# DLRM tower with a three-layer interaction network in raw Bass: reuse of the PSUM product buffer zD in the five-engine pipeline

A Trainium2 kernel in raw Bass, reviewed for correctness before it was run.

## The reference

~~~python
import numpy as np
import jax
import jax.numpy as jnp
def _softmax(x, axis=-1):
    return jax.nn.softmax(x, axis=axis)
def _gelu(x):
    return jax.nn.gelu(x, approximate=True)
def _silu(x):
    return jax.nn.silu(x)
def _sigmoid(x):
    return jax.nn.sigmoid(x)
def _layernorm(x, axis=-1, eps=1e-05):
    m = jnp.mean(x, axis=axis, keepdims=True)
    v = jnp.var(x, axis=axis, keepdims=True)
    return (x - m) / jnp.sqrt(v + eps)
def _scatter_add(tgt, idx, src, axis=0):
    return tgt.at[idx].add(src)
def _segment_sum(src, seg, n):
    return jax.ops.segment_sum(src, seg, n)
kernel_name = 'mk_dlrm_tower_d1_rec_r8_4650ed'
def setup_inputs(seed: int=0):
    np.random.seed(seed)
    _w = jnp.asarray
    def _rec_inputs():
        import jax
        import jax.numpy as jnp
        _tk = jax.random.key(seed)
        dense_ctx = jax.random.normal(jax.random.fold_in(_tk, 190), (2048, 16), jnp.float32)
        ids = jnp.stack([jax.random.randint(jax.random.fold_in(_tk, 200 + f), (2048,), 0, v, jnp.int32) for f, v in enumerate([125000, 1000, 1000, 125000, 125000, 1000, 1250, 1250, 1250, 12500, 1250, 1250, 12500, 1000, 125000, 12500, 12500, 1250, 125000, 1000, 1000, 12500, 1000, 125000, 1250, 1000, 125000, 1000, 12500, 125000, 12500, 125000, 12500, 12500, 125000, 12500, 125000, 12500, 1000])], axis=1)
        tbl_0 = 0.05 * jax.random.normal(jax.random.fold_in(_tk, 500 + 0), (125000, 16), jnp.float32)
        tbl_1 = 0.05 * jax.random.normal(jax.random.fold_in(_tk, 500 + 1), (1000, 16), jnp.float32)
        tbl_2 = 0.05 * jax.random.normal(jax.random.fold_in(_tk, 500 + 2), (1000, 16), jnp.float32)
        tbl_3 = 0.05 * jax.random.normal(jax.random.fold_in(_tk, 500 + 3), (125000, 16), jnp.float32)
        tbl_4 = 0.05 * jax.random.normal(jax.random.fold_in(_tk, 500 + 4), (125000, 16), jnp.float32)
        tbl_5 = 0.05 * jax.random.normal(jax.random.fold_in(_tk, 500 + 5), (1000, 16), jnp.float32)
        tbl_6 = 0.05 * jax.random.normal(jax.random.fold_in(_tk, 500 + 6), (1250, 16), jnp.float32)
        tbl_7 = 0.05 * jax.random.normal(jax.random.fold_in(_tk, 500 + 7), (1250, 16), jnp.float32)
        tbl_8 = 0.05 * jax.random.normal(jax.random.fold_in(_tk, 500 + 8), (1250, 16), jnp.float32)
        tbl_9 = 0.05 * jax.random.normal(jax.random.fold_in(_tk, 500 + 9), (12500, 16), jnp.float32)
        tbl_10 = 0.05 * jax.random.normal(jax.random.fold_in(_tk, 500 + 10), (1250, 16), jnp.float32)
        tbl_11 = 0.05 * jax.random.normal(jax.random.fold_in(_tk, 500 + 11), (1250, 16), jnp.float32)
        tbl_12 = 0.05 * jax.random.normal(jax.random.fold_in(_tk, 500 + 12), (12500, 16), jnp.float32)
        tbl_13 = 0.05 * jax.random.normal(jax.random.fold_in(_tk, 500 + 13), (1000, 16), jnp.float32)
        tbl_14 = 0.05 * jax.random.normal(jax.random.fold_in(_tk, 500 + 14), (125000, 16), jnp.float32)
        tbl_15 = 0.05 * jax.random.normal(jax.random.fold_in(_tk, 500 + 15), (12500, 16), jnp.float32)
        tbl_16 = 0.05 * jax.random.normal(jax.random.fold_in(_tk, 500 + 16), (12500, 16), jnp.float32)
        tbl_17 = 0.05 * jax.random.normal(jax.random.fold_in(_tk, 500 + 17), (1250, 16), jnp.float32)
        tbl_18 = 0.05 * jax.random.normal(jax.random.fold_in(_tk, 500 + 18), (125000, 16), jnp.float32)
        tbl_19 = 0.05 * jax.random.normal(jax.random.fold_in(_tk, 500 + 19), (1000, 16), jnp.float32)
        tbl_20 = 0.05 * jax.random.normal(jax.random.fold_in(_tk, 500 + 20), (1000, 16), jnp.float32)
        tbl_21 = 0.05 * jax.random.normal(jax.random.fold_in(_tk, 500 + 21), (12500, 16), jnp.float32)
        tbl_22 = 0.05 * jax.random.normal(jax.random.fold_in(_tk, 500 + 22), (1000, 16), jnp.float32)
        tbl_23 = 0.05 * jax.random.normal(jax.random.fold_in(_tk, 500 + 23), (125000, 16), jnp.float32)
        tbl_24 = 0.05 * jax.random.normal(jax.random.fold_in(_tk, 500 + 24), (1250, 16), jnp.float32)
        tbl_25 = 0.05 * jax.random.normal(jax.random.fold_in(_tk, 500 + 25), (1000, 16), jnp.float32)
        tbl_26 = 0.05 * jax.random.normal(jax.random.fold_in(_tk, 500 + 26), (125000, 16), jnp.float32)
        tbl_27 = 0.05 * jax.random.normal(jax.random.fold_in(_tk, 500 + 27), (1000, 16), jnp.float32)
        tbl_28 = 0.05 * jax.random.normal(jax.random.fold_in(_tk, 500 + 28), (12500, 16), jnp.float32)
        tbl_29 = 0.05 * jax.random.normal(jax.random.fold_in(_tk, 500 + 29), (125000, 16), jnp.float32)
        tbl_30 = 0.05 * jax.random.normal(jax.random.fold_in(_tk, 500 + 30), (12500, 16), jnp.float32)
        tbl_31 = 0.05 * jax.random.normal(jax.random.fold_in(_tk, 500 + 31), (125000, 16), jnp.float32)
        tbl_32 = 0.05 * jax.random.normal(jax.random.fold_in(_tk, 500 + 32), (12500, 16), jnp.float32)
        tbl_33 = 0.05 * jax.random.normal(jax.random.fold_in(_tk, 500 + 33), (12500, 16), jnp.float32)
        tbl_34 = 0.05 * jax.random.normal(jax.random.fold_in(_tk, 500 + 34), (125000, 16), jnp.float32)
        tbl_35 = 0.05 * jax.random.normal(jax.random.fold_in(_tk, 500 + 35), (12500, 16), jnp.float32)
        tbl_36 = 0.05 * jax.random.normal(jax.random.fold_in(_tk, 500 + 36), (125000, 16), jnp.float32)
        tbl_37 = 0.05 * jax.random.normal(jax.random.fold_in(_tk, 500 + 37), (12500, 16), jnp.float32)
        tbl_38 = 0.05 * jax.random.normal(jax.random.fold_in(_tk, 500 + 38), (1000, 16), jnp.float32)
        _rk = jax.random.fold_in(_tk, 7)
        W_top1 = 0.0606339 * jax.random.normal(jax.random.fold_in(_tk, 801), (272, 512), jnp.float32)
        W_top2 = 0.0441942 * jax.random.normal(jax.random.fold_in(_tk, 802), (512, 256), jnp.float32)
        W_top3 = 0.0625 * jax.random.normal(jax.random.fold_in(_tk, 803), (256, 1), jnp.float32)
        b_top1 = jnp.zeros((512,), jnp.float32)
        b_top2 = jnp.zeros((256,), jnp.float32)
        return (dense_ctx, ids, tbl_0, tbl_1, tbl_2, tbl_3, tbl_4, tbl_5, tbl_6, tbl_7, tbl_8, tbl_9, tbl_10, tbl_11, tbl_12, tbl_13, tbl_14, tbl_15, tbl_16, tbl_17, tbl_18, tbl_19, tbl_20, tbl_21, tbl_22, tbl_23, tbl_24, tbl_25, tbl_26, tbl_27, tbl_28, tbl_29, tbl_30, tbl_31, tbl_32, tbl_33, tbl_34, tbl_35, tbl_36, tbl_37, tbl_38, W_top1, b_top1, W_top2, b_top2, W_top3)
    dense_ctx, ids, tbl_0, tbl_1, tbl_2, tbl_3, tbl_4, tbl_5, tbl_6, tbl_7, tbl_8, tbl_9, tbl_10, tbl_11, tbl_12, tbl_13, tbl_14, tbl_15, tbl_16, tbl_17, tbl_18, tbl_19, tbl_20, tbl_21, tbl_22, tbl_23, tbl_24, tbl_25, tbl_26, tbl_27, tbl_28, tbl_29, tbl_30, tbl_31, tbl_32, tbl_33, tbl_34, tbl_35, tbl_36, tbl_37, tbl_38, W_top1, b_top1, W_top2, b_top2, W_top3 = _rec_inputs()
    def _L0_rec_setup():
        import jax, jax.numpy as jnp
        import numpy as np
        B, F0, D = (256, 39, 16)
        LAYER_SIZES = [128, 128, 128]
        key = jax.random.key(seed)
        ks = jax.random.split(key, 1 + 2 * len(LAYER_SIZES))
        inputs = jax.random.normal(ks[0], (B, F0, D), dtype=jnp.float32)
        out = {'inputs': inputs}
        field_nums = [F0]
        for i, size in enumerate(LAYER_SIZES):
            fk = field_nums[-1]
            fan_in = F0 * fk
            scale = np.sqrt(2.0 / (fan_in + size)).astype(np.float32)
            out[f'w{i}'] = jax.random.normal(ks[1 + 2 * i], (F0, fk, size), dtype=jnp.float32) * scale
            out[f'b{i}'] = jnp.zeros((size,), dtype=jnp.float32)
            field_nums.append(size // 2)
        return out
    _L0_rec_all = _L0_rec_setup()
    _L0_rec_in = {k: v for k, v in _L0_rec_all.items() if k in ('w0', 'w1', 'w2', 'b0', 'b1', 'b2')}
    del _L0_rec_all
    return {'dense_ctx': dense_ctx, 'ids': ids, 'tbl_0': tbl_0, 'tbl_1': tbl_1, 'tbl_2': tbl_2, 'tbl_3': tbl_3, 'tbl_4': tbl_4, 'tbl_5': tbl_5, 'tbl_6': tbl_6, 'tbl_7': tbl_7, 'tbl_8': tbl_8, 'tbl_9': tbl_9, 'tbl_10': tbl_10, 'tbl_11': tbl_11, 'tbl_12': tbl_12, 'tbl_13': tbl_13, 'tbl_14': tbl_14, 'tbl_15': tbl_15, 'tbl_16': tbl_16, 'tbl_17': tbl_17, 'tbl_18': tbl_18, 'tbl_19': tbl_19, 'tbl_20': tbl_20, 'tbl_21': tbl_21, 'tbl_22': tbl_22, 'tbl_23': tbl_23, 'tbl_24': tbl_24, 'tbl_25': tbl_25, 'tbl_26': tbl_26, 'tbl_27': tbl_27, 'tbl_28': tbl_28, 'tbl_29': tbl_29, 'tbl_30': tbl_30, 'tbl_31': tbl_31, 'tbl_32': tbl_32, 'tbl_33': tbl_33, 'tbl_34': tbl_34, 'tbl_35': tbl_35, 'tbl_36': tbl_36, 'tbl_37': tbl_37, 'tbl_38': tbl_38, 'W_top1': W_top1, 'b_top1': b_top1, 'W_top2': W_top2, 'b_top2': b_top2, 'W_top3': W_top3, 'L0_rec_w0': _L0_rec_in['w0'], 'L0_rec_w1': _L0_rec_in['w1'], 'L0_rec_w2': _L0_rec_in['w2'], 'L0_rec_b0': _L0_rec_in['b0'], 'L0_rec_b1': _L0_rec_in['b1'], 'L0_rec_b2': _L0_rec_in['b2']}
def reference(dense_ctx, ids, tbl_0, tbl_1, tbl_2, tbl_3, tbl_4, tbl_5, tbl_6, tbl_7, tbl_8, tbl_9, tbl_10, tbl_11, tbl_12, tbl_13, tbl_14, tbl_15, tbl_16, tbl_17, tbl_18, tbl_19, tbl_20, tbl_21, tbl_22, tbl_23, tbl_24, tbl_25, tbl_26, tbl_27, tbl_28, tbl_29, tbl_30, tbl_31, tbl_32, tbl_33, tbl_34, tbl_35, tbl_36, tbl_37, tbl_38, W_top1, b_top1, W_top2, b_top2, W_top3, L0_rec_w0, L0_rec_w1, L0_rec_w2, L0_rec_b0, L0_rec_b1, L0_rec_b2):
    import jax
    import jax.numpy as jnp
    def _L0_rec_ref(inputs, w0, w1, w2, b0, b1, b2):
        import jax, jax.numpy as jnp
        import numpy as np
        B, F0, D = (256, 39, 16)
        LAYER_SIZES = [128, 128, 128]
        x0 = inputs
        xk = inputs
        params = [(w0, b0), (w1, b1), (w2, b2)]
        n_layers = len(params)
        direct = []
        for idx, (W, b) in enumerate(params):
            z = jnp.einsum('bhd,bkd,hks->bsd', x0, xk, W) + b[None, :, None]
            z = jax.nn.relu(z)
            if idx != n_layers - 1:
                half = z.shape[1] // 2
                xk = z[:, :half, :]
                direct.append(z[:, half:, :])
            else:
                direct.append(z)
        logit = jnp.sum(jnp.concatenate(direct, axis=1), axis=-1)
        return logit
    e = jnp.stack([tbl_0[ids[:, 0]], tbl_1[ids[:, 1]], tbl_2[ids[:, 2]], tbl_3[ids[:, 3]], tbl_4[ids[:, 4]], tbl_5[ids[:, 5]], tbl_6[ids[:, 6]], tbl_7[ids[:, 7]], tbl_8[ids[:, 8]], tbl_9[ids[:, 9]], tbl_10[ids[:, 10]], tbl_11[ids[:, 11]], tbl_12[ids[:, 12]], tbl_13[ids[:, 13]], tbl_14[ids[:, 14]], tbl_15[ids[:, 15]], tbl_16[ids[:, 16]], tbl_17[ids[:, 17]], tbl_18[ids[:, 18]], tbl_19[ids[:, 19]], tbl_20[ids[:, 20]], tbl_21[ids[:, 21]], tbl_22[ids[:, 22]], tbl_23[ids[:, 23]], tbl_24[ids[:, 24]], tbl_25[ids[:, 25]], tbl_26[ids[:, 26]], tbl_27[ids[:, 27]], tbl_28[ids[:, 28]], tbl_29[ids[:, 29]], tbl_30[ids[:, 30]], tbl_31[ids[:, 31]], tbl_32[ids[:, 32]], tbl_33[ids[:, 33]], tbl_34[ids[:, 34]], tbl_35[ids[:, 35]], tbl_36[ids[:, 36]], tbl_37[ids[:, 37]], tbl_38[ids[:, 38]]], axis=1)
    z = _L0_rec_ref(e, L0_rec_w0, L0_rec_w1, L0_rec_w2, L0_rec_b0, L0_rec_b1, L0_rec_b2)
    z = z.reshape(z.shape[0], -1)
    h = jnp.concatenate([z, dense_ctx], axis=1)
    h = jnp.maximum(h @ W_top1 + b_top1, 0.0)
    h = jnp.maximum(h @ W_top2 + b_top2, 0.0)
    y = h @ W_top3
    return y
_drawn_inputs = setup_inputs
def setup_inputs(seed=0):
    import zlib
    import numpy as np
    out = dict(_drawn_inputs(seed))
    spreads = {'b_top1': (0.0, 2.0),
     'b_top2': (0.0, 2.0),
     'L0_rec_b0': (0.0, 0.341),
     'L0_rec_b1': (0.0, 0.538),
     'L0_rec_b2': (0.0, 0.8)}
    factors = {'tbl_0': 8.0,
     'tbl_1': 8.0,
     'tbl_2': 8.0,
     'tbl_3': 8.0,
     'tbl_4': 8.0,
     'tbl_5': 8.0,
     'tbl_6': 8.0,
     'tbl_7': 8.0,
     'tbl_8': 8.0,
     'tbl_9': 8.0,
     'tbl_10': 8.0,
     'tbl_11': 8.0,
     'tbl_12': 8.0,
     'tbl_13': 8.0,
     'tbl_14': 8.0,
     'tbl_15': 8.0,
     'tbl_16': 8.0,
     'tbl_17': 8.0,
     'tbl_18': 8.0,
     'tbl_19': 8.0,
     'tbl_20': 8.0,
     'tbl_21': 8.0,
     'tbl_22': 8.0,
     'tbl_23': 8.0,
     'tbl_24': 8.0,
     'tbl_25': 8.0,
     'tbl_26': 8.0,
     'tbl_27': 8.0,
     'tbl_28': 8.0,
     'tbl_29': 8.0,
     'tbl_30': 8.0,
     'tbl_31': 8.0,
     'tbl_32': 8.0,
     'tbl_33': 8.0,
     'tbl_34': 8.0,
     'tbl_35': 8.0,
     'tbl_36': 8.0,
     'tbl_37': 8.0,
     'tbl_38': 8.0,
     'L0_rec_w0': 8.0,
     'L0_rec_w1': 6.243,
     'L0_rec_w2': 4.797,
     'dense_ctx': 8.0}
    for name, (base, spread) in spreads.items():
        noise = np.random.default_rng([zlib.crc32(name.encode()), seed]).standard_normal(out[name].shape)
        drawn = base * np.exp(spread * noise) if base else spread * noise
        out[name] = jnp.asarray(drawn.astype(out[name].dtype))
    for name, factor in factors.items():
        out[name] = (out[name] * factor).astype(out[name].dtype)
    return out
~~~

## The kernel before

This version failed with a data race:

~~~text
RaceCondition: Single-core race (core 0)
WRITE(zD) without proper synchronization with prior op READ(zD) which is DVE instruction #31, but this WRITE is only synchronized with DVE instructions through #29.
Prior Instruction I-2772 : DVE TensorTensor wait:S[s_hiD]>=1 out=[dt.float32r@loD_set:[[2048, 128], [1, 1024]]] in=[dt.float32@zD_set:[[1024, 128], [1, 1024]], dt.float32@hiD_set:[[2048, 128], [1, 1024]]] op=AluOpType.subtract  update:S[s_loD]++1
Current Instruction I-2774 : DVE TensorTensor wait:S[s_hiD]>=1 out=[dt.float32@zD_set:[[1024, 128], [1, 1024]]] in=[dt.float32@bcA_set+4096:[[10240, 128], [1, 1024]], dt.float32@xk1_set:[[512, 128], [0, 2], [1, 512]]] op=AluOpType.mult  update:S[s_mulD]++1
~~~

~~~python
from contextlib import ExitStack
import concourse.bass as bass
from concourse import mybir
F32 = mybir.dt.float32
F32R = mybir.dt.float32r
I32 = mybir.dt.int32
ALU = mybir.AluOpType
ACT = mybir.ActivationFunctionType
P = 128
FIELDS = 39
D = 16
BATCH = 2048
HALF = 64
BLOCKS = BATCH // P
CHUNK = 512
DPC = CHUNK // P
STEPS = D // DPC
BCOLS = D * P
PITCH = BATCH * D + 1024
TILES = 20
SHIFTS = 3
TILES0 = 7
ROWS0 = SHIFTS * FIELDS
LAST0 = 2 * FIELDS
PAIRS = [("F", 0), ("P", 0), ("D", 0), ("P", 1), ("D", 1), ("P", 2), ("D", 2), ("P", 3), ("D", 3), ("F", 1)]
PAIRS0 = [("P", 0), ("F", 0), ("P", 1), ("F", 1)]
LOW_AFTER = {3: 0, 5: 1, 7: 2, 9: 3}
ORDER = [0, 2, 1, 4, 3, 6, 5, 7, 8, 9]
ORDER0 = [1, 3, 0, 2]
PER_STEP = {"F": 6, "D": 8, "P": 10}
AHEAD = {"F": 2, "D": 0, "P": 2}
BEFORE = {
    "F": {1: 0, 0: 2, 2: 4},
    "D": {1: 0, 0: 4, 2: 4},
    "P": {1: 0, 0: 4, 2: 6},
}
RF, RPZ, RPH, RPL, RDH, RDL = 3, 2, 4, 2, 2, 2
DOUBLE = 5
EARLY = 18
def build(nc, ins, y_out):
    x0_dram = nc.dram_tensor("x0_scratch", [2 * FIELDS, PITCH], F32).ap()
    w0c_dram = nc.dram_tensor("w0_columns_twice", [FIELDS, 2 * FIELDS, P], F32).ap()
    w0r_dram = nc.dram_tensor("w0_rows_twice", [2 * FIELDS, FIELDS, P], F32).ap()
    with ExitStack() as ctx:
        def sb(name, shape, dt=F32):
            return ctx.enter_context(nc.sbuf_tensor(name, shape, dt))
        def ps(name, shape):
            return ctx.enter_context(nc.psum_tensor(name, shape, F32))
        def sem(name):
            return ctx.enter_context(nc.semaphore(name))
        bcA = sb("bcA", [P, 2, 2 * DOUBLE, CHUNK])
        bcB = sb("bcB", [P, TILES - 2 * DOUBLE, CHUNK])
        rot = sb("rot", [ROWS0, TILES0, CHUNK])
        rep = sb("rep", [ROWS0, CHUNK])
        zF = sb("zF", [P, RF, 2, CHUNK])
        zP = sb("zP", [P, RPZ, 2, CHUNK])
        hiP = sb("hiP", [P, RPH, 2, CHUNK], F32R)
        loP = sb("loP", [P, RPL, 2, CHUNK], F32R)
        hiD = sb("hiD", [P, RDH, 2, CHUNK], F32R)
        loD = sb("loD", [P, RDL, 2, CHUNK], F32R)
        n_f, n_r = 3 + 4 + 4, 4 + 16 + 16
        wF = sb("wF", [P, n_f, P])
        wH = sb("wH", [P, n_r, P], F32R)
        wL = sb("wL", [P, n_r, P], F32R)
        columns = sb("columns", [P, 11])
        bias, bt1, bt2, wt3 = columns[:, 0:3], columns[:, 3:7], columns[:, 7:9], columns[:, 9:11]
        ids_sb = sb("ids_sb", [P, FIELDS], I32)
        emb = sb("emb", [P, FIELDS, D])
        dense = sb("dense", [P, D])
        ident = sb("ident", [P, P])
        x0T = sb("x0T", [FIELDS, 2, CHUNK])
        denseT = sb("denseT", [D, P])
        sum01 = sb("sum01", [P, CHUNK])
        sum2 = sb("sum2", [P, CHUNK])
        dir01 = sb("dir01", [P, CHUNK])
        dir2 = sb("dir2", [P, CHUNK])
        zsum = sb("zsum", [P, 2, P])
        wt1 = sb("wt1", [P, 2, 512])
        wt1d = sb("wt1d", [D, 512])
        wt2 = sb("wt2", [P, 4, 256])
        h1 = sb("h1", [P, 4, P])
        h2 = sb("h2", [P, 2, P])
        y_sb = sb("y_sb", [1, P])
        acc = ps("acc", [P, 2, CHUNK])
        xk1 = ps("xk1", [P, CHUNK])
        xk2 = ps("xk2", [P, CHUNK])
        repP = ps("repP", [P, CHUNK])
        zD = ps("zD", [P, 2, CHUNK])
        misc = ps("misc", [P, CHUNK])
        stage = bcA[:, :, :, :].rearrange("p a t n -> p (a t n)")
        raw1 = stage[:, 0:TILES * P].rearrange("p (t s) -> p t s", s=P)
        raw2 = stage[:, TILES * P:2 * TILES * P].rearrange("p (t s) -> p t s", s=P)
        o = 2 * TILES * P
        symA = stage[:ROWS0, o:o + TILES0 * P].rearrange("p (t s) -> p t s", s=P)
        symB = stage[:ROWS0, o + TILES0 * P:o + 2 * TILES0 * P].rearrange("p (t s) -> p t s", s=P)
        s_w0c = sem("s_w0_columns_twice")
        s_w0r = sem("s_w0_rows_twice")
        s_sym = sem("s_sym_in")
        s_raw = sem("s_raw_in")
        s_small = sem("s_small_in")
        s_edge = sem("s_edge_zeroed")
        s_added = sem("s_sym_added")
        s_wh = sem("s_weights_hi")
        s_wl = sem("s_weights_split")
        s_id0 = sem("s_ident_zeroed")
        s_id = sem("s_ident_ready")
        s_ids = sem("s_ids_in")
        s_gather = sem("s_gathered")
        s_tr = sem("s_transposed")
        s_trout = sem("s_transposes_read")
        s_x0w = [sem(f"s_x0_written{g}") for g in range(STEPS)]
        s_dense = sem("s_dense_in")
        s_rot = sem("s_rot_in")
        s_rep = sem("s_rep_in_psum")
        s_bcA = [sem(f"s_bcA_in{p}") for p in range(2)]
        s_bcB = [sem(f"s_bcB_in{p}") for p in range(2)]
        s_mulF = sem("s_mulF")
        s_mulP = sem("s_mulP")
        s_mulD = sem("s_mulD")
        s_hiP = sem("s_hiP")
        s_hiD = sem("s_hiD")
        s_loP = sem("s_loP")
        s_loD = sem("s_loD")
        s_usedF = sem("s_usedF")
        s_usedP = sem("s_usedP")
        s_usedD = sem("s_usedD")
        s_out = sem("s_acc_read")
        s_xk1 = sem("s_xk1_ready")
        s_xk2 = sem("s_xk2_ready")
        s_add01 = sem("s_dir01_added")
        s_add2 = sem("s_dir2_added")
        s_half01 = sem("s_sum01_halved")
        s_half2 = sem("s_sum2_halved")
        s_z01 = sem("s_zsum01_ready")
        s_z2 = sem("s_zsum2_ready")
        s_top = sem("s_top_psum")
        s_topr = sem("s_top_read")
        s_y = sem("s_y_out")
        class Step:
            def __init__(self, b, k, tail=False):
                self.b, self.k, self.tail = b, k, tail
            def n(self, kind, layer, i):
                cut = AHEAD[kind] if self.tail and layer == 2 else 0
                return AHEAD[kind] + PER_STEP[kind] * self.k + BEFORE[kind][layer] + i - cut
            def count(self, kind, local):
                return PER_STEP[kind] * STEPS * self.b + local
            def stage(self, layer):
                return 1 + 3 * self.k + {1: 0, 0: 1, 2: 2}[layer] - (1 if self.tail and layer == 2 else 0)
            def steps(self):
                return self.b * STEPS + self.k
        class Ahead(Step):
            def __init__(self):
                super().__init__(0, 0)
            def n(self, kind, layer, i):
                return i
            def stage(self, layer):
                return 0
            def steps(self):
                return -1
        def wait_count(eng, s, value):
            if isinstance(value, int) and value <= 0:
                return
            eng.wait_ge(s, value)
        def multiplied(st, layer, pos):
            kind, i = pairs_of(layer)[pos]
            return {"F": s_mulF, "D": s_mulD, "P": s_mulP}[kind], st.count(kind, st.n(kind, layer, i) + 1)
        def in_registers(eng, *values):
            return [v if isinstance(v, int) else eng.to_reg(v) for v in values]
        def pairs_of(layer):
            return PAIRS0 if layer == 0 else PAIRS
        def tiles_of(layer, pos):
            return 1 if layer == 0 and pos == 3 else 2
        def rows_of(layer, pos):
            return P if layer else (LAST0 if pos == 3 else ROWS0)
        def bc_pair(st, pos):
            if pos < DOUBLE:
                return bcA[:, st.k % 2, 2 * pos:2 * pos + 2, :]
            q = pos - DOUBLE
            return bcB[:, 2 * q:2 * q + 2, :]
        def weight(layer, pos, j):
            kind, i = pairs_of(layer)[pos]
            if kind == "F":
                return kind, {0: 0, 1: 3, 2: 7}[layer] + 2 * i + j
            before = sum(x != "F" for x, _ in pairs_of(layer)[:pos])
            return kind, {0: 0, 1: 4, 2: 20}[layer] + 2 * before + j
        def weights_of(layer):
            rows = P if layer else ROWS0
            raw = (symA, raw1, raw2)[layer]
            for pos in range(len(pairs_of(layer))):
                kind, w = weight(layer, pos, 0)
                tiles = tiles_of(layer, pos)
                yield kind, raw[:, 2 * pos:2 * pos + tiles, :], slice(w, w + tiles), rows
        def run(engine, body):
            body(0)
            with engine.Fori(1, BLOCKS - 1) as b:
                body(b)
            body(BLOCKS - 1)
        def first(b):
            return isinstance(b, int) and b == 0
        def last(b):
            return isinstance(b, int) and b == BLOCKS - 1
        def is_tail(b, k):
            return last(b) and k == STEPS - 1
        block = ctx.enter_context(nc.Block())
        @block.sync
        def _(sp):
            def load_ids(b):
                sp.dma_start(ids_sb[:, :], ins["ids"][bass.ds(b * P, P), :]).then_inc(s_ids, 16)
            def load_dense(b):
                sp.dma_start(dense[:, :], ins["dense_ctx"][bass.ds(b * P, P), :]).then_inc(s_dense, 16)
            def x0_rows(row, col, dims):
                return bass.AP(tensor=x0_dram.tensor, offset=col + row * PITCH, ap=dims)
            def load_rot(b, k):
                col = b * BCOLS + k * CHUNK
                for j in range(SHIFTS):
                    sp.dma_start(rot[j * FIELDS:(j + 1) * FIELDS, :, :],
                                 x0_rows(j, col, [[PITCH, FIELDS], [SHIFTS * PITCH, TILES0], [1, CHUNK]])
                                 ).then_inc(s_rot, 16)
                for j in range(SHIFTS):
                    sp.dma_start(rep[j * FIELDS:(j + 1) * FIELDS, :],
                                 x0_rows(0, col, [[PITCH, FIELDS], [1, CHUNK]])).then_inc(s_rot, 16)
            def load_bcA(b, k):
                col = b * BCOLS + k * CHUNK
                for h in range(2):
                    sp.dma_start(bcA[h * HALF:(h + 1) * HALF, k % 2, :, :],
                                 x0_rows(h, col, [[0, HALF], [2 * PITCH, 2 * DOUBLE], [1, CHUNK]])
                                 ).then_inc(s_bcA[k % 2], 16)
            def load_bcB(b, k, part):
                lo, hi = [(DOUBLE, 7), (7, 10)][part]
                col = b * BCOLS + k * CHUNK
                for h in range(2):
                    sp.dma_start(bcB[h * HALF:(h + 1) * HALF, 2 * (lo - DOUBLE):2 * (hi - DOUBLE), :],
                                 x0_rows(4 * lo + h, col, [[0, HALF], [2 * PITCH, 2 * (hi - lo)], [1, CHUNK]])
                                 ).then_inc(s_bcB[part], 16)
            def write_x0(b, g):
                col = b * BCOLS + g * CHUNK
                for twice in range(2):
                    sp.dma_start(x0_dram[twice * FIELDS:(twice + 1) * FIELDS, bass.ds(col, CHUNK)],
                                 x0T[:, g % 2, :]).then_inc(s_x0w[g], 16)
            load_ids(0)
            w0 = ins["L0_rec_w0"]
            for twice in range(2):
                sp.dma_start(w0c_dram[:, twice * FIELDS:(twice + 1) * FIELDS, :], w0).then_inc(s_w0c, 16)
                sp.dma_start(w0r_dram[twice * FIELDS:(twice + 1) * FIELDS, :, :], w0).then_inc(s_w0r, 16)
            for layer, raw in ((1, raw1), (2, raw2)):
                w = ins[f"L0_rec_w{layer}"].rearrange("h k s -> (h k) s")
                sp.dma_start(raw[:, 0:TILES - 1, :],
                             w[0:(TILES - 1) * P, :].rearrange("(t p) s -> p t s", p=P)).then_inc(s_raw, 16)
                sp.dma_start(raw[0:HALF, TILES - 1, :], w[(TILES - 1) * P:FIELDS * HALF, :]).then_inc(s_raw, 16)
            sp.wait_ge(s_w0c, 32)
            sp.wait_ge(s_w0r, 32)
            for j in range(SHIFTS):
                sp.dma_start(symA[j * FIELDS:(j + 1) * FIELDS, :, :],
                             bass.AP(tensor=w0c_dram.tensor, offset=j * P,
                                     ap=[[(2 * FIELDS + 1) * P, FIELDS], [SHIFTS * P, TILES0], [1, P]])
                             ).then_inc(s_sym, 16)
                sp.dma_start(symB[j * FIELDS:(j + 1) * FIELDS, :, :],
                             bass.AP(tensor=w0r_dram.tensor, offset=j * FIELDS * P,
                                     ap=[[(FIELDS + 1) * P, FIELDS], [SHIFTS * FIELDS * P, TILES0], [1, P]])
                             ).then_inc(s_sym, 16)
            sp.dma_start(columns[:, :], ins["columns"]).then_inc(s_small, 16)
            sp.dma_start(wt1[:, :, :], ins["W_top1"][0:2 * P, :].rearrange("(t p) n -> p t n", p=P)).then_inc(s_small, 16)
            sp.dma_start(wt1d[:, :], ins["W_top1"][2 * P:2 * P + D, :]).then_inc(s_small, 16)
            sp.dma_start(wt2[:, :, :], ins["W_top2"].rearrange("(t p) n -> p t n", p=P)).then_inc(s_small, 16)
            for g in range(STEPS):
                sp.wait_ge(s_trout, g + 1)
                write_x0(0, g)
                if g == 0:
                    sp.wait_ge(s_x0w[0], 32)
                    load_rot(0, 0)
            sp.wait_ge(s_gather, 16 * FIELDS)
            load_ids(1)
            sp.wait_ge(s_wl, 3)
            load_bcA(0, 0)
            load_bcB(0, 0, 0)
            load_bcB(0, 0, 1)
            sp.wait_ge(s_mulF, 2)
            sp.wait_ge(s_x0w[1], 32)
            load_rot(0, 1)
            def body(b):
                for k in range(STEPS):
                    st = Step(b, k, is_tail(b, k))
                    nb, nk = (b, k + 1) if k < STEPS - 1 else (b + 1, 0)
                    rb, rk = (b, k + 2) if k < STEPS - 2 else (b + 1, k - 2)
                    if not is_tail(b, k):
                        s, v = multiplied(st, 2, DOUBLE - 1)
                        used, written = in_registers(sp, v - PER_STEP[PAIRS[DOUBLE - 1][0]], 32 * nb + 32)
                        wait_count(sp, s, used)
                        sp.wait_ge(s_x0w[nk], written)
                        load_bcA(nb, nk)
                    if k == 0:
                        wait_count(sp, s_tr, 5 * b + 4)
                        load_dense(b)
                    if k == 1 and not first(b):
                        sp.wait_ge(s_topr, 3 * b)
                        sp.dma_start(y_out[bass.ds(b * P - P, P), :].rearrange("n a -> a n"), y_sb[:, :]).then_inc(s_y, 16)
                    if k == 2 and not last(b):
                        sp.wait_ge(s_gather, (16 * FIELDS) * b + 2 * 16 * FIELDS)
                        load_ids(b + 2)
                        for g in range(STEPS):
                            sp.wait_ge(s_trout, 5 * b + 4 + g + 1)
                            write_x0(b + 1, g)
                    if not (last(b) and k >= STEPS - 2):
                        used, written = in_registers(sp, st.count("F", st.n("F", 0, 1) + 1), 32 * rb + 32)
                        sp.wait_ge(s_mulF, used)
                        sp.wait_ge(s_x0w[rk], written)
                        load_rot(rb, rk)
                    if not is_tail(b, k):
                        sp.wait_ge(*multiplied(st, 2, 6))
                        load_bcB(nb, nk, 0)
                        sp.wait_ge(*multiplied(st, 2, 9))
                        load_bcB(nb, nk, 1)
            run(sp, body)
            sp.wait_ge(s_topr, 3 * BLOCKS)
            sp.dma_start(y_out[BATCH - P:BATCH, :].rearrange("n a -> a n"), y_sb[:, :]).then_inc(s_y, 16)
            sp.wait_ge(s_y, 16 * BLOCKS)
        @block.gpsimd
        def _(pool):
            nc.gpsimd.memset(ident[:, :], 0.0).then_inc(s_id0, 1)
            pool.wait_ge(s_id0, 1)
            nc.gpsimd.affine_select(out=ident[:, :], in_=ident[:, :], compare_op=ALU.not_equal, fill=1.0, base=0,
                                    pattern=[[-1, P]], channel_multiplier=1).then_inc(s_id, 1)
            def gather(field):
                pool.indirect_dma_start(emb[:, field, :], None, ins[f"tbl_{field}"][:, :],
                                        bass.IndirectOffsetOnAxis(ap=ids_sb[:, field:field + 1], axis=0)
                                        ).then_inc(s_gather, 16)
            def low(st, layer, i):
                n = st.n("P", layer, i)
                rows = P if layer else ROWS0
                pool.wait_ge(s_hiP, st.count("P", n + 1))
                wait_count(pool, s_usedP, st.count("P", n + 1 - RPL))
                nc.gpsimd.tensor_tensor(loP[:rows, n % RPL, :, :], zP[:rows, n % RPZ, :, :],
                                        hiP[:rows, n % RPH, :, :].bitcast(F32), ALU.subtract).then_inc(s_loP, 1)
            def finish2(b):
                pool.wait_ge(s_out, 12 * b + 13 - (1 if last(b) else 0))
                pool.wait_ge(s_add2, 3 * b + 2)
                nc.gpsimd.tensor_tensor(sum2[:, :], sum2[:, :], dir2[:, :], ALU.add).then_inc(s_add2, 1)
                pool.wait_ge(s_add2, 3 * b + 3)
                nc.gpsimd.tensor_tensor(sum2[:, 0:2 * P], sum2[:, 0:2 * P], sum2[:, 2 * P:4 * P],
                                        ALU.add).then_inc(s_half2, 1)
                pool.wait_ge(s_half2, b + 1)
                nc.gpsimd.tensor_tensor(zsum[:, 1, :], sum2[:, 0:P], sum2[:, P:2 * P], ALU.add).then_inc(s_z2, 1)
            pool.wait_ge(s_ids, 16)
            for f in range(FIELDS):
                gather(f)
            for i in range(2):
                low(Ahead(), 0, i)
            def body(b):
                late = [] if last(b) else list(range(0 if first(b) else EARLY, FIELDS))
                early = [] if last(b) else list(range(EARLY))
                def gathers(k, s):
                    todo, q, slots = (late, s + 10 * k, 20) if k < 2 else (early, s + 10 * (k - 2) - 2, 18)
                    fields = [] if q < 0 else todo[q * len(todo) // slots:(q + 1) * len(todo) // slots]
                    if first(b) and k == 0 and s == 0:
                        pool.wait_ge(s_ids, 32)
                        pool.wait_ge(s_tr, 4)
                    for f in fields:
                        gather(f)
                for k in range(STEPS):
                    st = Step(b, k, is_tail(b, k))
                    for i in range(4):
                        if k == 2 and i == 2 and not last(b):
                            pool.wait_ge(s_ids, 16 * b + 48)
                            pool.wait_ge(s_tr, 5 * b + 8)
                        low(st, 1, i)
                        gathers(k, i)
                        if i == 0 and k == 0 and not first(b):
                            finish2(b - 1)
                        if i == 0 and k >= 2:
                            pool.wait_ge(s_out, 12 * b + st.stage(1))
                            pool.wait_ge(s_add2, 3 * b + k - 2) if k == 3 else wait_count(pool, s_add2, 3 * b)
                            nc.gpsimd.tensor_tensor(sum2[:, :], sum2[:, :], dir2[:, :], ALU.add).then_inc(s_add2, 1)
                    if not is_tail(b, k):
                        for i in range(2):
                            low(st, 0, i)
                            gathers(k, 4 + i)
                    if k > 0:
                        pool.wait_ge(s_out, 12 * b + st.stage(1) + 1)
                        wait_count(pool, s_add01, 3 * b + k - 1)
                        nc.gpsimd.tensor_tensor(sum01[:, :], sum01[:, :], dir01[:, :], ALU.add).then_inc(s_add01, 1)
                    if k == STEPS - 1:
                        pool.wait_ge(s_add01, 3 * b + 3)
                        nc.gpsimd.tensor_tensor(sum01[:, 0:2 * P], sum01[:, 0:2 * P], sum01[:, 2 * P:4 * P],
                                                ALU.add).then_inc(s_half01, 1)
                        pool.wait_ge(s_half01, b + 1)
                        nc.gpsimd.tensor_tensor(zsum[:, 0, :], sum01[:, 0:P], sum01[:, P:2 * P],
                                                ALU.add).then_inc(s_z01, 1)
                    for i in range(4):
                        low(st, 2, i)
                        gathers(k, 6 + i)
            run(pool, body)
            finish2(BLOCKS - 1)
        @block.scalar
        def _(act):
            act.wait_ge(s_added, 1)
            def split_weights(layer):
                for kind, raw, w, rows in weights_of(layer):
                    dst = (wF if kind == "F" else wH)[:rows, w, :]
                    a = nc.scalar.activation(dst, raw, ACT.Copy)
                a.then_inc(s_wh, 1)
            split_weights(0)
            act.wait_ge(s_raw, 64)
            act.wait_ge(s_edge, 1)
            split_weights(1)
            split_weights(2)
            def high(st, layer, kind, i):
                n = st.n(kind, layer, i)
                rows = P if layer else ROWS0
                if kind == "P":
                    act.wait_ge(s_mulP, st.count("P", n + 1))
                    wait_count(act, s_usedP, st.count("P", n + 1 - RPH))
                    nc.scalar.activation(hiP[:rows, n % RPH, :, :], zP[:rows, n % RPZ, :, :],
                                         ACT.Copy).then_inc(s_hiP, 1)
                else:
                    act.wait_ge(s_mulD, st.count("D", n + 1))
                    wait_count(act, s_usedD, st.count("D", n + 1 - RDH))
                    nc.scalar.activation(hiD[:, n % RDH, :, :], zD[:, :, :], ACT.Copy).then_inc(s_hiD, 1)
            def maps(st, layer, b, k):
                n = st.stage(layer)
                kind, i = pairs_of(layer)[(ORDER if layer else ORDER0)[-1]]
                act.wait_ge({"F": s_usedF, "D": s_usedD, "P": s_usedP}[kind], st.count(kind, st.n(kind, layer, i) + 1))
                src = acc[:, n % 2, :]
                if layer < 2:
                    xk, ready = ((xk1, s_xk1), (xk2, s_xk2))[layer]
                    for h in range(2):
                        nc.scalar.activation(xk[h * HALF:(h + 1) * HALF, :], src[0:HALF, :], ACT.Relu,
                                             bias=bias[0:HALF, layer:layer + 1]).then_inc(ready, 1)
                    wait_count(act, s_z01, b) if k == 0 else wait_count(act, s_add01, 3 * b + k - 1)
                    dst = sum01 if k == 0 else dir01
                    nc.scalar.activation(dst[layer * HALF:(layer + 1) * HALF, :], src[HALF:P, :], ACT.Relu,
                                         bias=bias[HALF:P, layer:layer + 1]).then_inc(s_out, 1)
                else:
                    wait_count(act, s_z2, b) if k == 0 else wait_count(act, s_add2, 3 * b + k - 1)
                    dst = sum2 if k == 0 else dir2
                    nc.scalar.activation(dst[:, :], src, ACT.Relu, bias=bias[:, 2:3]).then_inc(s_out, 1)
            def rep_to_psum(c):
                act.wait_ge(s_rot, 96 * c + 96)
                nc.scalar.activation(repP[:ROWS0, :], rep[:, :], ACT.Copy).then_inc(s_rep, 1)
            def transposed(b, g, n):
                act.wait_ge(s_tr, n)
                wait_count(act, s_x0w[(g - 2) % STEPS], 32 * b + (32 if g >= 2 else 0))
                nc.scalar.activation(x0T[:, g % 2, :], misc[:FIELDS, :], ACT.Copy).then_inc(s_trout, 1)
            for g in range(STEPS):
                transposed(0, g, g + 1)
            rep_to_psum(0)
            act.wait_ge(s_small, 64)
            for i in range(2):
                high(Ahead(), 0, "P", i)
            maps(Ahead(), 0, 0, 0)
            def relu_top(dst, n, b_col):
                for m in range(n):
                    a = nc.scalar.activation(dst[:, m, :], misc[:, m * P:(m + 1) * P], ACT.Relu,
                                             bias=b_col[:, m:m + 1])
                return a
            def body(b):
                for k in range(STEPS):
                    st = Step(b, k, is_tail(b, k))
                    for pos, (kind, i) in enumerate(PAIRS):
                        if kind == "F":
                            continue
                        high(st, 1, kind, i)
                        if (kind, i) == ("P", 0) and not (first(b) and k == 0):
                            before = Step(b, k - 1) if k else Step(b - 1, STEPS - 1)
                            maps(before, 2, before.b, before.k)
                        if (kind, i) == ("P", 0) and k == 1 and not first(b):
                            act.wait_ge(s_top, 3 * b)
                            wait_count(act, s_y, 16 * b - 16)
                            nc.scalar.activation(y_sb[:, :], misc[0:1, 0:P], ACT.Copy).then_inc(s_topr, 1)
                        if (kind, i) == ("P", 1) and not is_tail(b, k):
                            rep_to_psum(st.steps() + 1)
                        if kind == "P" and k == 2 and not last(b):
                            transposed(b + 1, i, 5 * b + 4 + i + 1)
                    if not is_tail(b, k):
                        for i in range(2):
                            high(st, 0, "P", i)
                    maps(st, 1, b, k)
                    if k == 0 and not first(b):
                        act.wait_ge(s_top, 3 * b - 2)
                        relu_top(h1, 4, bt1).then_inc(s_topr, 1)
                    if k == 2:
                        act.wait_ge(s_tr, 5 * b + (5 if last(b) else 9))
                        wait_count(act, s_top, 3 * b - 2)
                        nc.scalar.activation(denseT[:, :], misc[:D, 0:P], ACT.Copy).then_inc(s_trout, 1)
                    for pos, (kind, i) in enumerate(PAIRS):
                        if kind == "F":
                            continue
                        high(st, 2, kind, i)
                        if (kind, i) == ("P", 0) and not is_tail(b, k):
                            nb, nk = (b, k + 1) if k < STEPS - 1 else (b + 1, 0)
                            maps(st, 0, nb, nk)
                            if k == 0 and not first(b):
                                act.wait_ge(s_top, 3 * b - 1)
                                relu_top(h2, 2, bt2).then_inc(s_topr, 1)
            run(act, body)
            maps(Step(BLOCKS - 1, STEPS - 1, True), 2, BLOCKS - 1, STEPS - 1)
            act.wait_ge(s_top, 3 * BLOCKS - 2)
            relu_top(h1, 4, bt1).then_inc(s_topr, 1)
            act.wait_ge(s_top, 3 * BLOCKS - 1)
            relu_top(h2, 2, bt2).then_inc(s_topr, 1)
            act.wait_ge(s_top, 3 * BLOCKS)
            act.wait_ge(s_y, 16 * BLOCKS - 16)
            nc.scalar.activation(y_sb[:, :], misc[0:1, 0:P], ACT.Copy).then_inc(s_topr, 1)
        @block.vector
        def _(dve):
            nc.vector.memset(raw1[HALF:P, TILES - 1, :], 0.0)
            nc.vector.memset(raw2[HALF:P, TILES - 1, :], 0.0).then_inc(s_edge, 1)
            dve.wait_ge(s_sym, 96)
            nc.vector.memset(symB[0:FIELDS, 0, :], 0.0).then_inc(s_edge, 1)
            dve.wait_ge(s_edge, 2)
            nc.vector.tensor_tensor(symA[:, :, :], symA[:, :, :], symB[:, :, :], ALU.add).then_inc(s_added, 1)
            for layer in range(3):
                dve.wait_ge(s_wh, layer + 1)
                for kind, raw, w, rows in weights_of(layer):
                    if kind != "F":
                        a = nc.vector.tensor_tensor(wL[:rows, w, :], raw, wH[:rows, w, :].bitcast(F32), ALU.subtract)
                a.then_inc(s_wl, 1)
            def multiply(st, layer, pos):
                kind, i = pairs_of(layer)[pos]
                n, rows, tiles = st.n(kind, layer, i), rows_of(layer, pos), tiles_of(layer, pos)
                if layer == 0:
                    x0, xk = rot[:rows, 2 * pos:2 * pos + tiles, :], repP
                else:
                    x0, xk = bc_pair(st, pos), (xk1, xk2)[layer - 1]
                xk = xk[:rows, :].unsqueeze(1).broadcast_to([rows, tiles, CHUNK])
                if kind == "F":
                    wait_count(dve, s_usedF, st.count("F", n + 1 - RF))
                    nc.vector.tensor_tensor(zF[:rows, n % RF, 0:tiles, :], x0, xk, ALU.mult).then_inc(s_mulF, 1)
                elif kind == "P":
                    wait_count(dve, s_loP, st.count("P", n + 1 - RPZ))
                    nc.vector.tensor_tensor(zP[:rows, n % RPZ, 0:tiles, :], x0, xk, ALU.mult).then_inc(s_mulP, 1)
                else:
                    wait_count(dve, s_hiD, st.count("D", n))
                    nc.vector.tensor_tensor(zD[:rows, 0:tiles, :], x0, xk, ALU.mult).then_inc(s_mulD, 1)
            def low(st, layer, i):
                n = st.n("D", layer, i)
                dve.wait_ge(s_hiD, st.count("D", n + 1))
                wait_count(dve, s_usedD, st.count("D", n + 1 - RDL))
                nc.vector.tensor_tensor(loD[:, n % RDL, :, :], zD[:, :, :], hiD[:, n % RDH, :, :].bitcast(F32),
                                        ALU.subtract).then_inc(s_loD, 1)
            def layer0(st, c):
                dve.wait_ge(s_rot, 96 * c + 96)
                dve.wait_ge(s_rep, c + 1)
                for pos in range(4):
                    multiply(st, 0, pos)
            layer0(Ahead(), 0)
            def body(b):
                for k in range(STEPS):
                    st = Step(b, k, is_tail(b, k))
                    for layer in (1, 2):
                        dve.wait_ge((s_xk1, s_xk2)[layer - 1], 2 * st.steps() + 2)
                        for pos, (kind, i) in enumerate(PAIRS):
                            if layer == 1 and pos == 0:
                                dve.wait_ge(s_bcA[k % 2], 32 * (2 * b + k // 2 + 1))
                            if layer == 1 and pos in (5, 7):
                                dve.wait_ge(s_bcB[pos // 7], 32 * st.steps() + 32)
                            multiply(st, layer, pos)
                            if pos in LOW_AFTER:
                                low(st, layer, LOW_AFTER[pos])
                        if layer == 1 and not is_tail(b, k):
                            layer0(st, st.steps() + 1)
            run(dve, body)
        @block.tensor
        def _(pe):
            pe.wait_ge(s_id, 1)
            def accumulate(st, layer, pos, begin, end):
                kind, i = pairs_of(layer)[pos]
                n, rows, stage_n = st.n(kind, layer, i), rows_of(layer, pos), st.stage(layer)
                dst = acc[:, stage_n % 2, :]
                if begin:
                    wait_count(pe, s_out, 12 * st.b + stage_n - 1)
                terms = []
                if kind == "F":
                    pe.wait_ge(s_mulF, st.count("F", n + 1))
                    for j in range(tiles_of(layer, pos)):
                        w = weight(layer, pos, j)[1]
                        terms.append((wF[:rows, w, :], zF[:rows, n % RF, j, :]))
                else:
                    hi, lo = ((hiP[:, n % RPH], loP[:, n % RPL]) if kind == "P" else
                              (hiD[:, n % RDH], loD[:, n % RDL]))
                    for part in range(2):
                        for j in range(2):
                            w = weight(layer, pos, j)[1]
                            if part == 0:
                                terms.append((wL[:rows, w, :], hi[:rows, j, :]))
                                terms.append((wH[:rows, w, :], hi[:rows, j, :]))
                            else:
                                terms.append((wH[:rows, w, :], lo[:rows, j, :]))
                    pe.wait_ge(s_hiP if kind == "P" else s_hiD, st.count(kind, n + 1))
                for q, (w, z) in enumerate(terms):
                    if kind != "F" and q == 4:
                        pe.wait_ge(s_loP if kind == "P" else s_loD, st.count(kind, n + 1))
                    mm = nc.tensor.matmul(dst, w, z, start=begin and q == 0, stop=end and q == len(terms) - 1)
                mm.then_inc({"F": s_usedF, "P": s_usedP, "D": s_usedD}[kind], 1)
            run_layer0 = [(pos, q == 0, q == 3) for q, pos in enumerate(ORDER0)]
            def transposes(g):
                for j in range(DPC):
                    t = nc.tensor.transpose(misc[:FIELDS, j * P:(j + 1) * P], emb[:, :, DPC * g + j], ident[:, :])
                t.then_inc(s_tr, 1)
            for g in range(STEPS):
                pe.wait_ge(s_gather, 16 * FIELDS)
                wait_count(pe, s_trout, g)
                transposes(g)
            pe.wait_ge(s_wl, 3)
            for pos, begin, end in run_layer0:
                accumulate(Ahead(), 0, pos, begin, end)
            def top1(b):
                pe.wait_ge(s_trout, 5 * b + (9 if not last(b) else 5))
                pe.wait_ge(s_z01, b + 1)
                pe.wait_ge(s_z2, b + 1)
                pe.wait_ge(s_small, 64)
                wait_count(pe, s_topr, 3 * b)
                for m in range(4):
                    cols = slice(m * P, (m + 1) * P)
                    for t in range(2):
                        nc.tensor.matmul(misc[:, cols], wt1[:, t, cols], zsum[:, t, :], start=(t == 0), stop=False)
                    mm = nc.tensor.matmul(misc[:, cols], wt1d[:, cols], denseT[:, :], start=False, stop=True)
                mm.then_inc(s_top, 1)
            def top2(b):
                pe.wait_ge(s_topr, 3 * b + 1)
                for m in range(2):
                    for t in range(4):
                        mm = nc.tensor.matmul(misc[:, m * P:(m + 1) * P], wt2[:, t, m * P:(m + 1) * P], h1[:, t, :],
                                              start=(t == 0), stop=(t == 3))
                mm.then_inc(s_top, 1)
            def top3(b):
                pe.wait_ge(s_topr, 3 * b + 2)
                for t in range(2):
                    mm = nc.tensor.matmul(misc[0:1, 0:P], wt3[:, t:t + 1], h2[:, t, :], start=(t == 0), stop=(t == 1))
                mm.then_inc(s_top, 1)
            def body(b):
                for k in range(STEPS):
                    st = Step(b, k, is_tail(b, k))
                    for q, pos in enumerate(ORDER):
                        group = k == 2 and not last(b) and q in (0, 2, 4, 6)
                        if group and q == 0:
                            pe.wait_ge(s_gather, 16 * FIELDS * b + 2 * 16 * FIELDS)
                            wait_count(pe, s_topr, 3 * b)
                        if group and q > 0:
                            pe.wait_ge(s_trout, 5 * b + 4 + q // 2)
                        accumulate(st, 1, pos, q == 0, q == 9)
                        if group:
                            transposes(q // 2)
                    if k == 0 and not first(b):
                        top1(b - 1)
                    if not is_tail(b, k):
                        for pos, begin, end in run_layer0:
                            accumulate(st, 0, pos, begin, end)
                    if k == 0 and not first(b):
                        top2(b - 1)
                    if k == 2:
                        pe.wait_ge(s_dense, 16 * b + 16)
                        wait_count(pe, s_trout, 5 * b + (4 if last(b) else 8))
                        wait_count(pe, s_topr, 3 * b)
                        nc.tensor.transpose(misc[:D, 0:P], dense[:, :], ident[:, :]).then_inc(s_tr, 1)
                    for q, pos in enumerate(ORDER):
                        accumulate(st, 2, pos, q == 0, q == 9)
                    if k == 0 and not first(b):
                        top3(b - 1)
            run(pe, body)
            top1(BLOCKS - 1)
            top2(BLOCKS - 1)
            top3(BLOCKS - 1)
_TABLES = [f"tbl_{i}" for i in range(FIELDS)]
_WEIGHTS = ["W_top1", "W_top2", "L0_rec_w0", "L0_rec_w1", "L0_rec_w2"]
_COLUMNS = ["L0_rec_b0", "L0_rec_b1", "L0_rec_b2", "b_top1", "b_top2", "W_top3"]
def kernel(**inputs):
    import numpy as np
    import concourse.bacc as bacc
    from concourse.bass_utils import run_bass_kernel_spmd
    nc = bacc.Bacc("TRN2", target_bir_lowering=False, num_devices=1)
    arrays, ins = {}, {}
    columns = np.concatenate([np.asarray(inputs[name]).reshape(-1, P).T for name in _COLUMNS], axis=1)
    for name in ["dense_ctx", "ids", "columns"] + _TABLES + _WEIGHTS:
        a = np.ascontiguousarray(columns if name == "columns" else inputs[name])
        if name == "ids":
            a = np.concatenate([a, a[:P]], axis=0)
        arrays[f"in_{name}"] = a
        ins[name] = nc.dram_tensor(f"in_{name}", a.shape, mybir.dt.from_np(a.dtype), kind="ExternalInput").ap()
    y = nc.dram_tensor("y", (BATCH, 1), F32, kind="ExternalOutput").ap()
    build(nc, ins, y)
    r = run_bass_kernel_spmd(nc, [arrays], core_ids=[0])
    return r.results[0]["y"]
~~~

## The change

The kernel gathers 39 embeddings per sample, runs three compressed-interaction layers and a three-matmul top. Products are made on VectorE. "F" pairs go to TensorE as plain fp32, while "P" and "D" pairs are split into high and low float32r parts by ScalarE plus GpSimd (P) or ScalarE plus VectorE (D). The change makes each new product written into the single buffer `zD` wait on `s_loD`, so it starts only after the subtraction that reads the previous product has completed.

~~~diff
--- before.py
+++ after.py
@@ -528,9 +528,9 @@
                 elif kind == "P":
                     wait_count(dve, s_loP, st.count("P", n + 1 - RPZ))
                     nc.vector.tensor_tensor(zP[:rows, n % RPZ, 0:tiles, :], x0, xk, ALU.mult).then_inc(s_mulP, 1)
                 else:
-                    wait_count(dve, s_hiD, st.count("D", n))
+                    wait_count(dve, s_loD, st.count("D", n))
                     nc.vector.tensor_tensor(zD[:rows, 0:tiles, :], x0, xk, ALU.mult).then_inc(s_mulD, 1)
             def low(st, layer, i):
                 n = st.n("D", layer, i)
                 dve.wait_ge(s_hiD, st.count("D", n + 1))
~~~

## The check

The check is the build for the chip, then a run in the instruction-level simulator with its race detector on. The run must end, and the outputs must be finite and agree with the reference within bounds. The ways it can end:

A. it passes
B. a data race: two accesses to the same memory (SBUF, PSUM or DRAM) that nothing orders, a PSUM bank conflict among them
C. a semaphore race: a wait that different increments can meet, or an increment or clear that is not ordered with a wait and can change what the wait sees
D. deadlock or hang: instructions wait on each other for ever, whether the build finds the cycle, the simulator stops, or the run times out
E. NaN or inf turns up in an output or on the way
F. wrong values: finite, but they differ from the reference by more than the check allows
G. a read of memory that was never written or still holds another tile's data, or an access out of bounds
H. the build refuses the kernel: no space, an operand or instruction that the hardware rules do not allow, or a check of the builder such as low-precision accumulation
I. the chip stops the program with an error

## The review, before the run

**The changed wait.** `wait_count(dve, s_loD, st.count("D", n))` holds product n until subtraction n-1 is complete. That subtraction itself waited on `s_hiD >= n`, so ScalarE's read of `zD` is covered too. VectorE issues D0, P1, low0, D1, P2, low1, D2, P3, low2, D3, F1, low3. Every low n-1 therefore precedes product n, and layer 2's first D (n=4) follows low3. The reported race is closed and VectorE does not block itself.

**Checked and found safe**
- `zP`: the write waits `s_loP >= n-1`. GpSimd's low waited on `s_hiP`, so both readers are covered.
- `zF`, `hiP`, `loP`, `hiD`, `loD`: each reuse waits on a `used` count at the ring depth. TensorE consumes F, P and D each in index order under `ORDER`.
- PSUM: acc 2 + xk1 1 + xk2 1 + repP 1 + zD 2 + misc 1 = 8 banks.
- `acc`: stage s starts at `s_out >= s-1`, so the same-parity bank has been read.
- `xk1`, `xk2`: rewritten only after TensorE used products that VectorE made later than its last reads of them.
- `bcA`: the wait is the previous step's layer-2 D1, the last reader of that parity. `bcB` waits on D2 and F1.
- `rot`, `rep`, `repP`: chained through `s_mulF`, `s_rot` and `s_rep` at 96 per step.
- `sum01`, `sum2`, `dir01`, `dir2`: `s_add*`, `s_half*` and `s_z*` order GpSimd against itself and against ScalarE.
- Layer 0 by shifts 0..19 with symmetrised weights is right, and the `d=0` plane of `symB` is zeroed.

**The place that deserves the least trust: step k=2 of a block that is not the last.** Here TensorE transposes the next block's embeddings between its layer-1 groups, and GpSimd starts the early gathers that overwrite `emb`.

GpSimd at `k == 2 and i == 2` runs `pool.wait_ge(s_tr, 5 * b + 8)` before `low(st, 1, 2)`. In block 0 that asks for 8.

`s_tr` gets 4 increments in the prologue and none in steps 0 and 1. Step 2 adds one per `transposes(q // 2)` at q = 0, 2, 4, 6, reaching 5, 6, 7, 8. The dense transpose comes later on TensorE. So the value 8 needs `transposes(3)`, at q=6.

On TensorE, `accumulate(st, 1, pos, q == 0, q == 9)` comes before `if group: transposes(q // 2)`. `ORDER[6]` is 5 and `PAIRS[5]` is `("P", 2)`. That accumulate has four high terms; at `q == 4` of its terms it waits `s_loP >= st.count("P", n + 1)`. Only GpSimd's `low(st, 1, 2)` supplies that increment.

The cycle:
- GpSimd waits for `s_tr = 8` before low P2.
- TensorE waits for low P2 before `transposes(3)`, which makes `s_tr = 8`.

Nothing else increments either semaphore. Earlier groups do get through. P0 and P1 have their lows from i=0 and i=1. D2 needs P3's product, which asks only for low P1. `s_trout >= 7` at q=6 is met by ScalarE after high P2. TensorE thus reaches P2's low terms and stops there; `s_tr` stays at 7.

The other engines follow. ScalarE's `transposed(1, 3, 8)` and SP's last `write_x0` wait on the same transpose, and VectorE runs out of buffers.

**Would something else show first?** The old race hit the second D product of block 0, long before step 2, so that run could not reveal this cycle. Steps 0 and 1 show no unordered access: the gathers into `emb` wait on `s_tr >= 4`, and `ids_sb` reloads wait on the full `s_gather` count. The pieces the builder must accept are unchanged except for one semaphore name.

Chances: A 4%, B 5%, C 2%, D 85%, E 1%, F 1%, G 1%, H 1%, I 0%.

Forecast: D

## The result

The version deadlocked.

~~~text
DeadlockException: Deadlock detected!
simulate(): machine quiescent with 40 timeline(s) still parked — deadlock:
  core 0 I-162: parked on SemWait { wait: SyncWait { sync_type: semaphore, id: 114, ant_name: Some("s_transposes_read"), wait_mode: sem_ge_imm, wait_value: Some(8), wait_reg: None }, receive_overhead_ns: 0 }
  core 0 I-1772: parked on SemWait { wait: SyncWait { sync_type: semaphore, id: 113, ant_name: Some("s_transposed"), wait_mode: sem_ge_imm, wait_value: Some(8), wait_reg: None }, receive_overhead_ns: 4 }
  core 0 I-2951: parked on SemWait { wait: SyncWait { sync_type: semaphore, id: 130, ant_name: Some("s_hiD"), wait_mode: sem_ge_imm, wait_value: Some(20), wait_reg: None }, receive_overhead_ns: 11 }
  core 0 I-4413: parked on DeviceAcquire { device: Engine { engine: PE, component: WAIT_STAGE }, role: OTHER, parts: DeviceParts { mask: 65535, mode: 0 } }
  core 0 I-4413: parked on SemWait { wait: SyncWait { sync_type: semaphore, id: 131, ant_name: Some("s_loP"), wait_mode: sem_ge_imm, wait_value: Some(25), wait_reg: None }, receive_overhead_ns: 29 }
  core 0 I-4414: parked on DeviceAcquire { device: Engine { engine: PE, component: WAIT_STAGE }, role: OTHER, parts: DeviceParts { mask: 65535, mode: 0 } }
  core 0 I-4415: parked on DeviceAcquire { device: Engine { engine: PE, component: WAIT_STAGE }, role: OTHER, parts: DeviceParts { mask: 65535, mode: 0 } }
  core 0 I-4416: parked on DeviceAcquire { device: Engine { engine: PE, component: WAIT_STAGE }, role: OTHER, parts: DeviceParts { mask: 65535, mode: 0 } }
  core 0 I-4417: parked on DeviceAcquire { device: Engine { engine: PE, component: WAIT_STAGE }, role: OTHER, parts: DeviceParts { mask: 65535, mode: 0 } }
  core 0 I-4418: parked on DeviceAcquire { device: Engine { engine: PE, component: WAIT_STAGE }, role: OTHER, parts: DeviceParts { mask: 65535, mode: 0 } }
  core 0 I-4420: parked on DeviceAcquire { device: Engine { engine: PE, component: WAIT_STAGE }, role: OTHER, parts: DeviceParts { mask: 65535, mode: 0 } }
  core 0 I-4421: parked on DeviceAcquire { device: Engine { engine: PE, component: WAIT_STAGE }, role: OTHER, parts: DeviceParts { mask: 65535, mode: 0 } }
  core 0 I-4429: parked on DeviceAcquire { device
~~~

## The repair

A later version passed the same check. Against the failing version:

~~~diff
--- before.py
+++ after.py
@@ -468,7 +468,7 @@
                             nc.scalar.activation(y_sb[:, :], misc[0:1, 0:P], ACT.Copy).then_inc(s_topr, 1)
                         if (kind, i) == ("P", 1) and not is_tail(b, k):
                             rep_to_psum(st.steps() + 1)
-                        if kind == "P" and k == 2 and not last(b):
+                        if kind == "D" and k == 2 and not last(b):
                             transposed(b + 1, i, 5 * b + 4 + i + 1)
                     if not is_tail(b, k):
                         for i in range(2):
@@ -631,15 +631,15 @@
                 for k in range(STEPS):
                     st = Step(b, k, is_tail(b, k))
                     for q, pos in enumerate(ORDER):
-                        group = k == 2 and not last(b) and q in (0, 2, 4, 6)
-                        if group and q == 0:
+                        group = k == 2 and not last(b) and 1 <= q <= STEPS
+                        if group and q == 1:
                             pe.wait_ge(s_gather, 16 * FIELDS * b + 2 * 16 * FIELDS)
                             wait_count(pe, s_topr, 3 * b)
-                        if group and q > 0:
-                            pe.wait_ge(s_trout, 5 * b + 4 + q // 2)
+                        if group and q > 1:
+                            pe.wait_ge(s_trout, 5 * b + 4 + q - 1)
                         accumulate(st, 1, pos, q == 0, q == 9)
                         if group:
-                            transposes(q // 2)
+                            transposes(q - 1)
                     if k == 0 and not first(b):
                         top1(b - 1)
                     if not is_tail(b, k):
~~~

## Which parts matter

Each of these was run through the same check:

- only the part of the repair at lines 471 to 471 (from `if kind == "P" and k == 2 and not last(b):`) of the failing version: deadlocked, as before
- only the part of the repair at lines 634 to 642 (from `group = k == 2 and not last(b) and q in (0, 2, 4, 6)`) of the failing version: deadlocked, as before

## Why

**The fault.** Two lines wait on each other in step k=2 of block 0. Neither is the changed line.

On GpSimd, at `k == 2 and i == 2`, `pool.wait_ge(s_tr, 5 * b + 8)` stands before `low(st, 1, i)`. It protects `emb`, which the early gathers for a later block overwrite. With b=0 it asks for 8. The low of P2, which follows it, is the only source of the next `s_loP` increment.

On TensorE, `accumulate(st, 1, pos, q == 0, q == 9)` stands before `transposes(q // 2)`. At q=6, `ORDER[6]` is 5 and `PAIRS[5]` is `("P", 2)`. That accumulate waits for P2's low part before its last two matmuls. Only after it does `transposes(3)` raise `s_tr` from 7 to 8.

So GpSimd holds back the low of P2 until `transposes(3)` is done, and TensorE holds back `transposes(3)` until the low of P2 is done.

**The message.** For P2, n = 2 + 10·2 + 0 + 2 = 24, so TensorE waits for `s_loP` 25. This is I-4413. The `WAIT_STAGE` entries shown are on PE; one carries I-4413's own number and the rest are numbered after it.

- I-162 waits for `s_transposes_read` 8, which is SP's wait for g=3 before `write_x0`.
- I-1772 waits for `s_transposed` 8. GpSimd's wait and ScalarE's `transposed(1, 3, 8)` both ask for that value.
- I-2951 waits for `s_hiD` 20. D3 has n = 16 + 3 = 19, so this is VectorE's `low` for D3. ScalarE's `high` of D3 comes after `transposed(1, 3, 8)`, so it never runs.

**The repair.** The TensorE part moves the four transposes to q = 1 to 4. `transposes(3)` now follows `ORDER[4]`, which is P1. Its low stands before GpSimd's wait, so that wait can be met, and the cycle is gone.

That move creates a demand on ScalarE. `transposes(0)` now follows D0, which needs the `high` of D0. With `if kind == "P"`, ScalarE waits for `s_tr` 5 right after P0, before the `high` of D0, and that is a new cycle. Changing the test to `if kind == "D"` puts each read after the `high` of the matching D.

The runs agree that both parts are needed. The ScalarE part alone deadlocked, since P2 still comes before `transposes(3)`. The TensorE part alone deadlocked too. The tool text of neither run is shown, so both reasons, the P0/D0 cycle among them, are read from the code. Together they cure the fault: the waits that protect `emb` and `misc` remain; those on TensorE and ScalarE move with the transposes, and GpSimd's wait stays where it was.

**What has nothing to do with it.** The change from `s_hiD` to `s_loD` before a `zD` write closes the earlier race, and the repair keeps it. The cycle's lines were already in the earlier version, which stopped at the race first. That it would also have hung without the race stop is not run.

**Not settled.** The list is cut off, so it does not show whether I-1772 is on GpSimd or ScalarE, nor where the other of the two is listed.

## On a chip

Yes: the code makes two engines wait on semaphores that only the other can raise, so the kernel would hang on a chip and the execute would time out. This rests on the code and on the Trainium skill's page "Debugging Trainium Hangs", which lists an unsatisfiable set of semaphore waits as a cause of kernel hangs; no chip run is shown.

## The review in hindsight

The review was right, and the deciding step was counting where `s_tr` reaches 8: "So the value 8 needs `transposes(3)`, at q=6." It then put the P2 accumulate before that transpose and GpSimd's wait before the low of P2. The tool's `s_loP` 25 and `s_transposes_read` 8 agree with it.

One small step was wrong: "VectorE runs out of buffers." VectorE was parked on `s_hiD` 20, the `low` for D3, because ScalarE sits in `transposed(1, 3, 8)` before the `high` of D3. The buffer waits up to there are met: F1 needs `s_usedF` 13 and D3 needs `s_loD` 19. This touches only a consequence, not the cycle.

## What to carry to other kernels

When a repair lets a run get past its first error, check the waits that the earlier run never reached; here the cycle lay two steps beyond the race. For each wait, find the increment that meets it, then list what stands before that increment on its own engine, and see whether any of it needs something that comes after the wait. When work is moved to another place on one engine, check the matching wait on its partner too: each half of this repair alone still deadlocked.
